# A change to a kernel

A Trainium2 kernel in raw Bass. Each change is traced through the code before it is run; then its result is given, and at the end why.

## The inputs

The reference program's inputs, by name, type and shape:

~~~text
x: float32 [8, 256, 128]
ctx_1024: float32 [8, 256, 128]
mask_BxS_ik0: int32 [8, 256]
mask_Bx1x1xS2_ff0: float32 [8, 1, 1, 256]
L0_ffn_W1: float32 [512, 128]
L0_ffn_b1: float32 [512]
L0_ffn_W2: float32 [128, 512]
L0_ffn_b2: float32 [128]
L1_xattn_Wq: float32 [128, 1024]
L1_xattn_Wkv: float32 [128, 2048]
L1_xattn_Wout: float32 [1024, 128]
L1_xattn_bout: float32 [128]
L1_ffn_bn_gamma: float32 [128]
L1_ffn_bn_beta: float32 [128]
L1_ffn_w_q: float32 [2048, 128]
L1_ffn_keys_p: float32 [8, 32, 2, 128]
L1_ffn_down: float32 [8192, 128]
L1_ffn_up: float32 [8192, 128]
L2_xattn_Wq: float32 [128, 128]
L2_xattn_bq: float32 [128]
L2_xattn_Wk: float32 [128, 128]
L2_xattn_bk: float32 [128]
L2_xattn_Wv: float32 [128, 128]
L2_xattn_bv: float32 [128]
L2_xattn_Wo: float32 [128, 128]
L2_xattn_bo: float32 [128]
L2_ffn_w_red: float32 [128, 16]
L2_ffn_wg: float32 [8, 16]
L2_ffn_W1: float32 [8, 128, 256]
L2_ffn_b1: float32 [8, 256]
L2_ffn_W2: float32 [8, 256, 128]
L2_ffn_b2: float32 [8, 128]
L3_xattn_Wq: float32 [128, 1024]
L3_xattn_Wk: float32 [128, 1024]
L3_xattn_Wv: float32 [128, 1024]
L3_xattn_Wo: float32 [1024, 128]
L3_ffn_gate_w: float32 [8, 128]
L3_ffn_we_gate: float32 [8, 128, 128]
L3_ffn_we_up: float32 [8, 128, 128]
L3_ffn_we_down: float32 [8, 128, 128]
L3_ffn_ws_gate: float32 [256, 128]
L3_ffn_ws_up: float32 [256, 128]
L3_ffn_ws_down: float32 [128, 256]
~~~

## The kernel

This version passes the check below. Parts that the changes do not touch are left out, as marked.

~~~python
from contextlib import ExitStack
import concourse.bass as bass
from concourse import mybir
from concourse.alu_op_type import AluOpType as ALU
ACT = mybir.ActivationFunctionType
AX = mybir.AxisListType.X
F32 = mybir.dt.float32
BF16 = mybir.dt.bfloat16
I32 = mybir.dt.int32
U32 = mybir.dt.uint32
P = 128
D = 128
BATCH, SEQ = 8, 256
TOKENS = BATCH * SEQ
TILES = TOKENS // P
TPB = SEQ // P
HEADS = 16
PAIRS = HEADS // 2
STEPS = PAIRS // 2
BIG = 3.0e38
GROUP = 512
GROUPS = TOKENS // GROUP
TPG = GROUP // P
EPS = 1e-5
# ... lines 25 to 31 stand in the diff
    layer.ctx, layer.xn, layer.ln, layer.stat, layer.stages = c["ctx"], c["xn"], c["ln"], c["stat"], c["stages"]
class Wide:
    def __init__(self, kind, base, number):
        self.kind, self.wide, self.number = kind, True, number
        take_counts(self, base)
        self.pairs = number * BATCH * PAIRS
        self.batches, self.values = number * BATCH, number * BATCH * 4
        self.after = dict(base, ctx=base["ctx"] + BATCH, xn=base["xn"] + TPB * BATCH, ln=base["ln"] + BATCH,
                          stat=base["stat"] + 7 * BATCH, stages=base["stages"] + 1)
class Narrow:
    def __init__(self, kind, base, number):
        self.kind, self.wide, self.number = kind, False, number
        take_counts(self, base)
        self.after = dict(base, ctx=base["ctx"] + (BATCH if kind == "raw" else 0), xn=base["xn"] + TPB * BATCH, ln=base["ln"] + BATCH,
                          stat=base["stat"] + 7 * BATCH, stages=base["stages"] + 1)
    def g(self, b):
        return BATCH * self.number + b
    def lns(self, m):
        return BATCH * self.number + m + 1
def known_below(g, n):
    return isinstance(g, int) and g < n
def build(nc, w, out, layers):
    with ExitStack() as ctx:
        def sb(name, shape, dt=F32):
            return ctx.enter_context(nc.sbuf_tensor("sb_" + name, shape, dt))
        def sem(name):
            return ctx.enter_context(nc.semaphore(name))
        x = sb("x", [P, TILES, D])
        xn_all = sb("xn_all", [P, TILES, D])
        xnT_all = sb("xnT_all", [P, TOKENS])
        ident = sb("ident", [P, P])
        identB = sb("identB", [P, P], BF16)
        triB = sb("triB", [P, 2, P], BF16)
        onesB = sb("onesB", [P, P], BF16)
        headmask = sb("headmask", [P, HEADS])
        stats = sb("stats", [P, TILES, 6])
        mv = sb("mv", [P, TILES, 2])
# ... lines 69 to 75 stand in the diff
        ctxT_in = sb("ctxT_in", [P, SEQ])
        ctxT = sb("ctxT", [P, SEQ])
        xn = sb("xn", [P, TPB, D])
        xnT = sb("xnT", [P, SEQ])
        QT = sb("QT", [P, PAIRS, SEQ])
        KM = sb("KM", [P, PAIRS, 2, SEQ])
        VP = sb("VP", [P, TPB, HEADS, P])
        both = sb("both", [P, 4096])
        OT = sb("OT", [P, PAIRS, SEQ])
        flat_pt = (both[:, 0:2048], both[:, 2048:4096], KM[:].rearrange("p a b c -> p (a b c)")[:, 0:2048],
                   KM[:].rearrange("p a b c -> p (a b c)")[:, 2048:4096])
        KMS = QT[:, 0:4, :]
        KV = QT[:, 4:8, :].rearrange("p (b f) n -> p b f n", b=2)
        QA, OTN = OT[:, 0:4, :], OT[:, 4:8, :].rearrange("p a b -> p (a b)")
        flat_vp = VP[:].rearrange("p a b c -> p (a b c)")
        XA = flat_vp[:, 0:2048].rearrange("p (b i s d) -> p b i s d", b=2, i=TPB, s=4)
        VPN = flat_vp[:, 2048:4096].rearrange("p (b t s r c) -> p b t s r c", b=2, t=TPB, s=4, r=4)
# ... lines 93 to 99 left out
        QK = KM
        PRW = both[:].rearrange("p (g h i k) -> p g h i k", g=4, h=2, i=TPB)
        PTW = QT[:].rearrange("p a b -> p (a b)").rearrange("p (g h i q) -> p g h i q", g=2, h=2, i=TPB)
        VW = VP[:].rearrange("p a b c -> p (a b c)")[:, 0:2048].rearrange("p (i n) -> p i n", i=TPB)
# ... lines 104 to 107 left out
        rowmask = sb("rowmask", [P, TILES], I32)
# ... lines 109 to 116 left out
        WO3 = sb("WO3", [P, PAIRS, D])
        WQ2, WK2, WV2, WO2 = (sb(n, [P, D]) for n in ("WQ2", "WK2", "WV2", "WO2"))
        bq2, bk2 = (sb(n, [P, 1]) for n in ("bq2", "bk2"))
        bo1, bo2, bq2row = (sb(n, [P, D]) for n in ("bo1", "bo2", "bq2row"))
        bv2 = sb("bv2", [P, D])
        psum = ctx.enter_context(nc.psum_tensor("bank", [P, 8 * GROUP], F32))
        bank = [psum[:, i * GROUP:(i + 1) * GROUP] for i in range(8)]
        x_in, x_rest_in = sem("x_in"), sem("x_rest_in")
        const_in = sem("const_in")
        rowmask_in, keymask_in = sem("rowmask_in"), sem("keymask_in")
        rowpen_ready = sem("rowpen_ready")
        w_in = [sem(f"w_in{i}") for i in range(8)]
        ctx_in, nat_in, ctx_all_in = sem("ctx_in"), sem("nat_in"), sem("ctx_all_in")
        pre_done, pre_out = sem("pre_done"), sem("pre_out")
        n_half, n_copied = sem("n_half"), sem("n_copied")
        out_done = sem("out_done")
        setup_done = sem("setup_done")
# ... lines 134 to 140 stand in the diff
        n_ln, n_xnT, n_kq, n_kq_out, n_vq = sem("n_ln"), sem("n_xnT"), sem("n_kq"), sem("n_kq_out"), sem("n_vq")
        n_km, n_ka, n_xa, n_vp, n_masks = sem("n_km"), sem("n_ka"), sem("n_xa"), sem("n_vp"), sem("n_masks")
        n_s, n_max, n_t, n_qa, n_st = sem("n_s"), sem("n_max"), sem("n_t"), sem("n_qa"), sem("n_st")
        n_exp, n_av, n_ot, n_back = sem("n_exp"), sem("n_av"), sem("n_ot"), sem("n_back")
        n_inv, n_fin, n_out = sem("n_inv"), sem("n_fin"), sem("n_out")
        n_biased, n_added, n_added0 = sem("n_biased"), sem("n_added"), sem("n_added0")
        wq_ready = sem("wq_ready")
        w_scores, w_pen, w_neg, w_exp = sem("w_scores"), sem("w_pen"), sem("w_neg"), sem("w_exp")
        w_turn = sem("w_turn")
        w_inv, w_norm, w_turned = sem("w_inv"), sem("w_norm"), sem("w_turned")
        w_pt = [sem("w_pt0"), sem("w_pt1")]
        w_av, w_ot = sem("w_av"), sem("w_ot")
        w_qk, w_qk_out, w_v, w_v_out = sem("w_qk"), sem("w_qk_out"), sem("w_v"), sem("w_v_out")
        w_ln, w_ln_out, w_out, w_added = sem("w_ln"), sem("w_ln_out"), sem("w_out"), sem("w_added")
# ... lines 155 to 175 stand in the diff
        for kind in kinds[:layers]:
            if kind.startswith("ffn"):
                plan.append(FeedForward(kind, now))
            elif kind in ("rows", "keys"):
                plan.append(Wide(kind, now, ("rows", "keys").index(kind)))
# ... lines 181 to 187 stand in the diff
                A.zeros = zeros
        ctxT_v = w["ctxT"]
        ctxN_v = w["ctx"]
        ffn = feed_forward(nc, ctx, sb, sem, S, w)
        keys_all = ffn.WKQ[:].rearrange("p a b -> p (a b)")
        block = ctx.enter_context(nc.Block())
        layer_of = {k: i for i, k in enumerate(kinds)}
        weights = {"rows": (WQ1, WK1, WV1, WO1), "keys": (WQ3, WK3, WV3, WO3), "bias": (WQ2, WK2, WV2, WO2)}
        @block.sync
        def _(sp):
            sp.dma_start(x[:, 0:TPB, :], w["x"][:, 0:TPB, :]).then_inc(x_in, 16)
            sp.dma_start(ctxT_in[:], ctxT_v[:, 0:SEQ]).then_inc(ctx_in, 16)
            for dst, name in ((headmask, "headmask"), (ident, "ident"), (identB, "identB"), (triB, "triB")):
                sp.dma_start(dst[:], w[name]).then_inc(const_in, 16)
            sp.dma_start(x[:, TPB:TILES, :], w["x"][:, TPB:TILES, :]).then_inc(x_rest_in, 16)
            sp.dma_start(ctxN, ctxN_v[0]).then_inc(nat_in, 16)
            ffn.loads(sp, "ffn0")
# ... lines 205 to 214 left out
            for A in layers_attn:
                more = A is not layers_attn[-1]
                if A.kind == "keys":
                    sp.wait_ge(ffn.lnT_done, 3 * GROUPS)
                    sp.dma_start(keymask, w["keymask"].broadcast_to([P, TOKENS])).then_inc(keymask_in, 16)
                if A.kind == "bias":
                    sp.wait_ge(stage_done, A.stages - 1)
# ... lines 222 to 232 left out
                if A is layers_attn[0]:
                    for kind, pairs in layer_weights:
                        if kind.startswith("ffn"):
                            ffn.loads(sp, kind)
# ... lines 237 to 241 left out
            for kind, pairs in layer_weights:
                sp.wait_ge(w_in[layer_of[kind]], 16 * (len(pairs) or ffn.n_loads(kind)))
            sp.wait_ge(w_in[1], 16 * ffn.n_loads("ffn0"))
# ... lines 245 to 247 left out
            if plan[-1].kind == "ffn3":
                for g in range(GROUPS):
                    sp.wait_ge(ffn.added[3], g + 2)
                    tiles = slice(TPG * g, TPG * g + TPG)
                    sp.dma_start(out[:, tiles, :], x[:, tiles, :]).then_inc(out_done, 16)
                sp.wait_ge(out_done, 16 * GROUPS)
            else:
                sp.wait_ge(stage_done, len(plan))
# ... lines 256 to 267 left out
        def narrow_tensor(pe, A):
            WQ, WK, WV, WO = weights.get(A.kind, (None,) * 4)
            biased_kind = A.kind == "bias"
            def turn_norm(m):
                pe.wait_ge(xn_ready, A.xn + TPB * m + TPB)
# ... lines 273 to 336 left out
            def turn_queries(b):
# ... lines 338 to 341 left out
                for half_ in range(2):
                    for s in range(2):
                        for i in range(TPB):
                            at = s * SEQ + (0 if i == 1 else P)
                            last = pe.transpose(bank[4 + half_][:, at:at + P], XA[:, b % 2, i, 2 * half_ + s, :],
# ... lines 347 to 396 left out
            def turn_back(b, half_):
                pe.wait_ge(n_ot, 2 * A.g(b) + half_ + 1)
                pe.wait_ge(n_exp, 3 * A.g(b) + 3)
                for s in range(2):
                    for i in range(TPB):
                        at = (2 * half_ + s) * SEQ + (0 if i == 1 else P)
                        to = s * SEQ + i * P
                        last = pe.transpose(bank[6 + half_][:, to:to + P], OTN[:, at:at + P], ident[:])
# ... lines 405 to 407 left out
            if A.stages:
                pe.wait_ge(stage_done, A.stages)
            else:
                pe.wait_ge(const_in, 16 * 4)
            pe.wait_ge(zeros_done, A.zeros)
# ... lines 413 to 455 left out
        def narrow_scalar(act, A):
# ... lines 457 to 485 left out
            def copy_half(n, k):
                at = 3 * A.g(n) + k
                act.wait_ge(n_s, at + 1)
                if 3 * n + k >= 2:
                    act.wait_ge(n_max, at - 1)
                act.activation(halves[:, at % 2, :], psum[:, 2 * GROUP:4 * GROUP], ACT.Copy).then_inc(n_copied, 1)
# ... lines 492 to 511 left out
            if A.stages:
                act.wait_ge(stage_done, A.stages)
# ... lines 514 to 539 left out
        def narrow_vector(dve, A, following):
            biased_kind = A.kind == "bias"
            def normalise(m):
                dve.wait_ge(newton_step, LN_CHAIN * (A.ln + m + 1))
# ... lines 544 to 547 left out
                for i in range(TPB):
                    dve.tensor_scalar(xn[:, i, :], x[:, TPB * m + i, :], mv[:, i, 0:1], rstd[:, i:i + 1],
                                      ALU.subtract, ALU.mult).then_inc(xn_ready, 1)
# ... lines 551 to 553 left out
            def queries(m):
# ... lines 555 to 557 left out
                for i in range(TPB):
                    last = dve.tensor_tensor(own_queries(m, i),
                                             bank[2][:, SEQ + i * P:SEQ + (i + 1) * P].rearrange(
                                                 "p (r s c) -> p r s c", r=4, s=4),
                                             bq2row[:].rearrange("p (r s c) -> p r s c", r=4, s=4), ALU.add)
                last.then_inc(n_xa, 1)
            def add_out(b, where):
# ... lines 565 to 567 left out
                dve.tensor_tensor(xb, where[:, 0:SEQ].rearrange("p (i d) -> p i d", i=TPB), xb, ALU.add)\
                   .then_inc(n_added, 1)
            def maxima(n, k):
                at = 3 * A.g(n) + k
                dve.wait_ge(n_s, at + 1)
# ... lines 573 to 575 left out
                dve.wait_ge(n_copied, at + 1)
                reduce_half(n, k, 2, halves[:, at % 2, :]).then_inc(n_max, 1)
# ... lines 578 to 588 left out
            def finish(b, half_):
# ... lines 590 to 597 left out
                for s in range(2):
                    last = dve.tensor_tensor(own[:, 2 * half_ + s], src[:, s, :, :, 0:8],
                                             inv[:, s].unsqueeze(3).broadcast_to([P, TPB, 4, 8]), ALU.mult)
                last.then_inc(n_fin, 1)
            if not A.stages:
# ... lines 603 to 605 left out
                dve.tensor_reduce(slabmask[:], headmask[:].rearrange("p (r s) -> p s r", s=4), AX, ALU.add)\
                   .then_inc(n_masks, 1)
                dve.tensor_reduce(oneat[:], ident[:].rearrange("p (r c) -> p c r", c=32)[:, 0:32:16, :], AX, ALU.add)\
                   .then_inc(n_masks, 1)
                dve.wait_ge(n_masks, 2)
                dve.tensor_scalar(notat[:], oneat[:], -1.0, 1.0, ALU.mult, ALU.add).then_inc(n_masks, 1)
# ... lines 612 to 614 left out
            dve.wait_ge(zeros_done, A.zeros)
# ... lines 616 to 642 left out
            if biased_kind:
                for back in range(BATCH - 3, BATCH):
                    add_out(back, bank[2 + back % 2])
                    if back == BATCH - 2 and following:
                        dve.wait_ge(n_added, back + 1)
                        ffn.early_stats(dve, following)
                dve.wait_ge(n_added, BATCH)
            else:
                if following:
                    dve.wait_ge(n_added0, BATCH - 1)
                    ffn.early_stats(dve, following)
                dve.wait_ge(n_added0, BATCH)
            dve.nop().then_inc(stage_done, 1)
        def narrow_pool(pool, A):
            biased_kind = A.kind == "bias"
            def key_forms(m):
# ... lines 659 to 665 left out
                for s in range(4):
                    last = pool.tensor_scalar(KMS[:, s, :], src, slabmask[:, s:s + 1], zero1[:],
                                              ALU.mult, ALU.add)
# ... lines 669 to 671 left out
                for half_ in range(2):
                    at = 1 - half_
                    last = pool.tensor_scalar(KV[:, m % 2, half_, :], src, notat[:, at:at + 1], oneat[:, at:at + 1],
                                              ALU.mult, ALU.add)
                last.then_inc(n_ka, 1)
            def own_parts(m):
                pool.wait_ge(xn_ready, A.xn + TPB * m + TPB)
# ... lines 679 to 683 left out
            def own_values(m):
# ... lines 685 to 689 left out
                    pool.wait_ge(n_av, 2 * A.g(m - 2) + 2)
                for kt in range(TPB):
                    to = VPN[:, m % 2, kt, :, :, 0:8].rearrange("p s r c -> p r s c")
                    if biased_kind:
                        last = pool.tensor_tensor(to, values_all[:, TPB * m + kt, :].rearrange(
                            "p (r s c) -> p r s c", r=4, s=4),
                            bv2[:].rearrange("p (r s c) -> p r s c", r=4, s=4), ALU.add)
                    else:
                        last = pool.tensor_copy(to, ctxN[:, kt, :].rearrange("p (r s c) -> p r s c", r=4, s=4))
                last.then_inc(n_vp, 1)
            def bias_residual(m):
                pool.wait_ge(xn_ready, A.xn + TPB * m + TPB)
                xb = x[:, TPB * m:TPB * m + TPB, :]
                pool.tensor_tensor(xb, xb, bo2[:].unsqueeze(1).broadcast_to([P, TPB, D]), ALU.add).then_inc(n_biased, 1)
            def add_heads(b):
                pool.wait_ge(n_fin, 2 * A.g(b) + 2)
# ... lines 706 to 716 stand in the diff
                pool.wait_ge(w_in[layer_of[A.kind]], 16 * 9)
                key_forms(0)
                bias_residual(0)
            else:
                key_forms(0)
                own_parts(0)
            own_values(0)
# ... lines 724 to 730 stand in the diff
                        bias_residual(m)
                    key_forms(m)
                    own_values(m)
                if b >= 0 and not biased_kind:
                    add_heads(b)
        def clear(pool, A):
            pool.memset(VP[:], 0.0).then_inc(zeros_done, 1)
            pool.wait_ge(zeros_done, A.zeros - 1)
            pool.memset(VPN[:].rearrange("p b t s r c -> p (b t s r) c")[:, :, 8:9], 1.0).then_inc(zeros_done, 1)
        def wide_parts(eng, step):
            for u in range(STEPS):
                step("first", 0, u)
            with eng.Fori(1, BATCH - 1) as b:
                for u in range(STEPS):
                    step("loop", b, u)
            for u in range(STEPS):
                step("last", BATCH - 1, u)
# ... lines 748 to 751 left out
        def wide_tensor(pe, A):
# ... lines 753 to 757 left out
            def norm(b):
                pe.wait_ge(xn_ready, A.xn + TPB * b + TPB)
# ... lines 760 to 840 left out
            def step(part, b, u):
                more, behind = part != "last", part != "first"
# ... lines 843 to 868 left out
            pe.wait_ge(stage_done, A.stages)
# ... lines 870 to 875 left out
            wide_parts(pe, step)
# ... lines 877 to 882 left out
        def wide_scalar(act, A):
# ... lines 884 to 914 left out
            def step(part, b, u):
                more, behind = part != "last", part != "first"
# ... lines 917 to 930 left out
            act.wait_ge(stage_done, A.stages)
            queries_keys(0, 1)
            wide_parts(act, step)
# ... lines 934 to 938 left out
        def wide_vector(dve, A, following):
# ... lines 940 to 946 left out
            def normalise(b):
                dve.wait_ge(newton_step, LN_CHAIN * (A.ln + b + 1))
                for i in range(TPB):
                    dve.tensor_scalar(xn[:, i, :], x[:, TPB * b + i, :], mv[:, i, 0:1], rstd[:, i:i + 1],
                                      ALU.subtract, ALU.mult).then_inc(xn_ready, 1)
# ... lines 952 to 965 left out
            def add_out(b):
# ... lines 967 to 970 left out
                dve.tensor_tensor(xb, bank[7][:, 0:SEQ].rearrange("p (i d) -> p i d", i=TPB), xb, ALU.add)\
                   .then_inc(w_added, 1)
            def maxima(b, t):
# ... lines 974 to 982 left out
                for i in range(TPB):
                    mask = pen[:, i:i + 1].broadcast_to([P, SEQ]) if A.kind == "rows" else pen[:]
                    for h in range(2):
                        dve.tensor_tensor_reduce(PRW[:, t % 4, h, i, :], s[:, h, i, :], mask, -1.0, BIG, ALU.add,
# ... lines 987 to 998 left out
            def step(part, b, u):
                more, behind = part != "last", part != "first"
# ... lines 1001 to 1029 left out
            if A.kind == "rows":
                dve.wait_ge(rowmask_in, 16)
                dve.tensor_scalar(rowpen[:], rowmask[:], -1.0, PENALTY, ALU.add, ALU.mult).then_inc(rowpen_ready, 1)
# ... lines 1033 to 1037 left out
            norm_out(0)
            queries_keys(0, 0)
            values(0, 0)
            wide_parts(dve, step)
            last_b = BATCH - 1
            copy_pt(last_b, 6)
            copy_pt(last_b, 7)
            if following:
                ffn.early_stats(dve, following)
            add_out(last_b)
            dve.wait_ge(w_added, A.batches + BATCH)
            dve.nop().then_inc(stage_done, 1)
        def wide_pool(pool, A):
            def step(part, b, u):
                for t in (2 * u, 2 * u + 1):
                    pool.wait_ge(w_inv, A.pairs + PAIRS * b + t + 1)
                    for i in range(TPB):
# ... lines 1055 to 1068 stand in the diff
        @block.tensor
        def _(pe):
            for A in plan:
                if isinstance(A, Wide):
                    wide_tensor(pe, A)
                elif isinstance(A, Narrow):
                    narrow_tensor(pe, A)
                else:
                    ffn.tensor(pe, A)
        @block.scalar
        def _(act):
            for A in plan:
                if isinstance(A, Wide):
                    wide_scalar(act, A)
                elif isinstance(A, Narrow):
                    narrow_scalar(act, A)
                else:
                    ffn.scalar(act, A)
        def norm_stats(dve, A, b):
            base = A.stat + 7 * b
            for i in range(TPB):
                dve.bn_stats(stats[:, i, :], x[:, TPB * b + i, :]).then_inc(stat_step, 1)
            dve.wait_ge(stat_step, base + 2)
            own_wait(dve)
# ... lines 1093 to 1099 stand in the diff
        def start_vector(dve, A):
            if A.kind != "bias":
                take_context(dve, A, 0)
            norm_stats(dve, A, 0)
        @block.vector
        def _(dve):
            ffn.setup_vector(dve)
            for A, following in zip(plan, plan[1:] + [None]):
                if isinstance(A, Wide):
                    wide_vector(dve, A, following)
                elif isinstance(A, Narrow):
# ... lines 1111 to 1131 stand in the diff
                pool.wait_ge(w_in[layer_of[A.kind]], 16 * WIDE_LOADS[A.kind])
                pool.tensor_scalar(wq[:], wq[:], 64 ** -0.5, 1.0, ALU.mult, ALU.mult).then_inc(wq_ready, 1)
            else:
                clear(pool, A)
        @block.gpsimd
        def _(pool):
            for A, following in zip(plan, plan[1:] + [None]):
                if isinstance(A, Wide):
                    wide_pool(pool, A)
# ... lines 1141 to 1147 stand in the diff
        take_counts(self, base)
        self.index = int(kind[3:])
        norms = 3 if kind == "ffn1" else 2
        self.after = dict(base, xn=base["xn"] + TILES, ln=base["ln"] + norms,
                          stat=base["stat"] + 2 * TILES + 6 + (GROUPS + 4 if norms == 3 else 0),
                          stages=base["stages"] + 1)
EARLY = TILES - TPB
NE_USED = 1024
CHUNKS = NE_USED // P
PK_HEADS, NK, TOPK = 8, 32, 8
BANDS = ((0, 1, 8, 0), (1, 2, 4, 8), (2, 4, 2, 12), (4, 8, 1, 16))
CANDIDATES = 20
EXPERTS = 8
CAPACITY = 640
# ... lines 1162 to 1170 stand in the diff
    abssum = sb("abssum", [P, 2])
    onesF = sb("onesF", [P, P])
    half, neghalf = sb("half", [P, 2]), sb("neghalf", [P, 2])
    above, below = OT[:, 0:2, :].rearrange("p a b -> p (a b)"), OT[:, 2:4, :].rearrange("p a b -> p (a b)")
    absjunk = OT[:, 4:6, :].rearrange("p a b -> p (a b)")
    hidden = QT[:].rearrange("p a b -> p (a b)").rearrange("p (s n) -> p s n", s=4)
    WKQ, keysT = sb("WKQ", [P, 16, P]), sb("keysT", [P, 512])
    AK = QT[:, 0:2, :].rearrange("p a b -> p (a b)")
    downT, up = sb("downT", [P, NE_USED]), sb("up", [P, CHUNKS, D])
    gamma, beta = sb("gamma", [P, 1]), sb("beta", [P, 1])
    bnstats, bnmv = sb("bnstats", [P, GROUPS, 6]), sb("bnmv", [P, 2])
    bn_a, bn_c = sb("bn_a", [P, 1]), sb("bn_c", [P, 1])
    xbT = QT[:, 2, :].rearrange("p (a b) -> p a b", a=2)
    sims = OT[:].rearrange("p a b -> p (a b)").rearrange("p (g n) -> p g n", g=4)
    top = sb("top", [P, 2, 16, TOPK])
    combos = QT[:, 4, 0:PK_HEADS * CANDIDATES].rearrange("p (h n) -> p h n", h=PK_HEADS)
    best = sb("best", [P, 2, PK_HEADS, TOPK])
    pairsum = KM[:].rearrange("p a b c -> p (a b c)").rearrange("p (r n) -> p r n", r=4)
    gated = both[:].rearrange("p (r n) -> p r n", r=4)
# ... lines 1190 to 1202 left out
    before = sb("before", [P, P], BF16)
    gt = {n: sb("g_" + n, [P, TILES, EXPERTS]) for n in ("lg", "m8", "e8", "idxf", "oh1", "oh2", "comb", "t1", "pre", "r")}
    idx8 = sb("idx8", [P, TILES, EXPERTS], U32)
# ... lines 1206 to 1209 left out
    act_ring = both[:, 0:2048].rearrange("p (r n) -> p r n", r=4)
    gated_ring = both[:, 2048:4096].rearrange("p (r n) -> p r n", r=4)
    shared_u = VP[:].rearrange("p a b c -> p (a b c)")[:, 0:2048].rearrange("p (r n) -> p r n", r=4)
    first_acts = [KM[:].rearrange("p a b c -> p (a b c)")[:, n * GROUP:(n + 1) * GROUP] for n in range(8)]
    first_acts += [VP[:].rearrange("p a b c -> p (a b c)")[:, n * GROUP:(n + 1) * GROUP] for n in range(8)]
    shared_out = OT[:].rearrange("p (g a) b -> p g (a b)", g=GROUPS)
# ... lines 1216 to 1245 left out
    sh_down, sh_out, sh_added = sem("sh_down"), sem("sh_out"), sem("sh_added")
    class Programs:
        pass
    F = Programs()
    F.lnT_done, F.added, F.WKQ, F.sums = lnT_done, added, WKQ, mixed
    lists = {
        "ffn0": ((W1T, "W1T"), (W2T, "W2T"), (b1c, "b1c"), (b2c, "b2c")),
        "ffn1": ((WKQ, "WKQ"), (keysT, "keysT"), (downT, "downT"), (up, "up"), (gamma, "gamma"), (beta, "beta")),
        "ffn2": ((F1, "F1"), (F2, "F2"), (f1b, "f1b"), (b2pad, "b2pad"), (wredT, "wredT"), (wg, "wg"),
                 (sel, "sel"), (iota8, "iota8")),
        "ffn3": ((gateW[:, 1, :], "gateW3"), (WG, "WG"), (WU, "WU"), (WD, "WD"), (SG, "SG"), (SU, "SU"), (SD, "SD"),
                 (before, "before")),
    }
    layer_no = {"ffn0": 1, "ffn1": 3, "ffn2": 5, "ffn3": 7}
    def loads(sp, kind):
        for dst, name in lists[kind]:
# ... lines 1262 to 1279 stand in the diff
                dve.tensor_scalar(xn_all[:, i, :], x[:, i, :], mv[:, i, 0:1], rstd[:, i:i + 1],
                                  ALU.subtract, ALU.mult).then_inc(xn_ready, 1)
    def norm_tensor(pe, A):
        for g in range(GROUPS):
            pe.wait_ge(xn_ready, A.xn + TPG * (g + 1))
            for i in range(TPG):
                last = pe.transpose(bank[g][:, i * P:(i + 1) * P], xn_all[:, TPG * g + i, :], ident[:])
            last.then_inc(lnT_done, 1)
    def norm_scalar(act, A):
        for g in range(GROUPS):
            act.wait_ge(lnT_done, GROUPS * A.index + g + 1)
            act.activation(xnT_all[:, g * GROUP:(g + 1) * GROUP], bank[g][:], ACT.Copy).then_inc(xnT_ready, 1)
    def back_tensor(pe, A, g, home):
        pe.wait_ge(outT_ready[A.index], g + 1)
        pe.wait_ge(added[A.index], g + 1)
        for i in range(TPG):
            last = pe.transpose(home[:, i * P:(i + 1) * P], outT[:, i * P:(i + 1) * P], ident[:])
        last.then_inc(back_done[A.index], 1)
    def add_vector(dve, A, g, home):
# ... lines 1299 to 1302 left out
        dve.tensor_tensor(xg, home[:].rearrange("p (i d) -> p i d", i=TPG), xg, ALU.add).then_inc(added[A.index], 1)
    def known_zero(g):
        return isinstance(g, int) and g == 0
    def groups(eng, body):
        body(0)
        with eng.Fori(1, GROUPS) as g:
            body(g)
    def with_adds(dve, A, home, body, before_last):
# ... lines 1311 to 1313 left out
        add_vector(dve, A, GROUPS - 1, home)
    def tensor0(pe, A):
        pe.wait_ge(setup_done, 2)
# ... lines 1317 to 1320 left out
        def body(g):
            if known_zero(g):
                pe.wait_ge(xnT_ready, GROUPS * A.index + GROUPS)
# ... lines 1324 to 1339 left out
        back_tensor(pe, A, GROUPS - 1, bank[5])
# ... lines 1341 to 1357 left out
    def vector0(dve, A, before_last):
        def ternary():
            dve.wait_ge(abs_sum, 1)
            dve.tensor_scalar(half[:], bank[6][:, 0:2], 1.0 / (512 * D), 1e-8, ALU.mult, ALU.max)\
               .then_inc(scale_ready, 1)
            dve.wait_ge(scale_ready, 1)
            dve.tensor_scalar(neghalf[:], half[:], -0.5, None, ALU.mult).then_inc(scale_ready, 1)
            dve.wait_ge(scale_ready, 2)
            dve.tensor_scalar(half[:], half[:], 0.5, None, ALU.mult).then_inc(scale_ready, 1)
            dve.wait_ge(scale_ready, 3)
            for n, wt in enumerate((W1T, W2T)):
# ... lines 1369 to 1375 left out
                dve.tensor_tensor(wt[:], wt[:], below, ALU.add).then_inc(tern_step, 1)
# ... lines 1377 to 1383 left out
    def steps1(eng, step):
        far = TILES
        for t in range(TPG):
            step(t, far, t, t)
        with eng.Fori(1, GROUPS - 1) as g:
            for t in range(TPG):
                step(far, far, TPG * g + t, t)
        for t in range(TPG):
            step(far, TPG - 1 - t, TILES - TPG + t, t)
# ... lines 1393 to 1396 left out
    def tensor1(pe, A):
# ... lines 1398 to 1421 left out
        def step(first, last_, i, t):
# ... lines 1423 to 1445 left out
        pe.wait_ge(xnT_ready, GROUPS * A.index + GROUPS)
# ... lines 1447 to 1452 left out
        steps1(pe, step)
# ... lines 1454 to 1457 left out
    def scalar1(act, A):
# ... lines 1459 to 1482 left out
        def step(first, last_, i, t):
# ... lines 1484 to 1501 left out
        steps1(act, step)
    def pool1(pool, A):
        def step(first, last_, i, t):
            pool.wait_ge(sims_ready, i + 1)
            s = sims[:, t % 4, :].rearrange("p (h q k) -> p h q k", h=PK_HEADS, q=2)
            for h in range(PK_HEADS):
                if first > 0 or h >= 4:
                    pool.wait_ge(gated_ready, PK_HEADS * i + h - 3)
                dst = pairsum[:, h % 4, :].rearrange("p (i j) -> p i j", i=NK)
                pool.tensor_tensor(dst, s[:, h, 0, :].unsqueeze(2).broadcast_to([P, NK, NK]),
                                   s[:, h, 1, :].unsqueeze(1).broadcast_to([P, NK, NK]), ALU.add)\
                    .then_inc(sum_ready, 1)
        steps1(pool, step)
    def vector1(dve, A, before_last):
        norm_vector(dve, A)
        dve.wait_ge(xnT_ready, GROUPS * A.index + GROUPS)
        for g in range(GROUPS):
            dve.bn_stats(bnstats[:, g, :], xnT_all[:, g * GROUP:(g + 1) * GROUP]).then_inc(stat_step, 1)
        at = A.stat + 2 * TILES + 6
# ... lines 1521 to 1527 stand in the diff
        dve.tensor_tensor(bn_a[:], rstd[:, 0:1], gamma[:], ALU.mult).then_inc(bn_step, 1)
        dve.wait_ge(bn_step, 1)
        dve.tensor_tensor(bn_c[:], bnmv[:, 0:1], bn_a[:], ALU.mult).then_inc(bn_step, 1)
        dve.wait_ge(bn_step, 2)
        dve.tensor_tensor(bn_c[:], beta[:], bn_c[:], ALU.subtract).then_inc(bn_ready, 1)
        def tops(i, t, lo, hi):
            if lo == 0:
                dve.wait_ge(sims_ready, i + 1)
                S["own_wait"](dve)
            for n in range(lo, hi):
                dve.max(top[:, t % 2, n, :], sims[:, t % 4, n * NK:(n + 1) * NK]).then_inc(top_done, 1)
        def combine(i, t):
            dve.wait_ge(top_done, 16 * i + 16)
            pair = top[:, t % 2].rearrange("p (h q) k -> p h q k", q=2)
            for lo, hi, n, at in BANDS:
                dst = combos[:, :, at:at + (hi - lo) * n].rearrange("p h (a b) -> p h a b", b=n)
                dve.tensor_tensor(dst, pair[:, :, 0, lo:hi].unsqueeze(3).broadcast_to([P, PK_HEADS, hi - lo, n]),
                                  pair[:, :, 1, 0:n].unsqueeze(2).broadcast_to([P, PK_HEADS, hi - lo, n]), ALU.add)\
                   .then_inc(combos_done, 1)
        def bests(i, t, lo, hi):
            if lo == 0:
                dve.wait_ge(combos_done, len(BANDS) * (i + 1))
                S["own_wait"](dve, 1)
            for h in range(lo, hi):
                dve.max(best[:, t % 2, h, :], combos[:, h, :]).then_inc(best_done, 1)
        def mix(i, t):
            dve.wait_ge(wT_done, PK_HEADS * i + PK_HEADS)
            dve.wait_ge(act_ready[1], 2 * i + 2)
            for half_ in range(2):
                hg = HG[:, t % 2, 4 * half_:4 * half_ + 4, :]
                wt = bank[4 + half_][:].rearrange("p (c n) -> p c n", c=4)
                dve.tensor_tensor(hg, wt, hg, ALU.mult).then_inc(mixed, 1)
        def add_tile(i):
            dve.wait_ge(back_done[1], i + 1)
            xi = x[:, bass.ds(i, 1), :].rearrange("p a d -> p (a d)")
            dve.tensor_tensor(xi, bank[7][:, 0:D], xi, ALU.add).then_inc(added[1], 1)
        def step(first, last_, i, t):
            dve.wait_ge(best_done, PK_HEADS * i + PK_HEADS)
            for h in range(PK_HEADS):
# ... lines 1567 to 1570 left out
                dve.scalar_tensor_tensor(out=gated[:, h % 4, :], in0=pairsum[:, h % 4, :],
                                         scalar=best[:, t % 2, h, TOPK - 1:TOPK], in1=sig_bank(h),
                                         op0=ALU.is_ge, op1=ALU.mult).then_inc(gated_ready, 1)
# ... lines 1574 to 1588 left out
        steps1(dve, step)
# ... lines 1590 to 1600 left out
    def up3(pe, g, n):
        if known_zero(g) and n < 2:
            pe.wait_ge(sh_act, 2 * GROUPS - 1 + n)
# ... lines 1604 to 1635 left out
    def pool3(pool, A):
        def product(q):
# ... lines 1638 to 1640 left out
            pool.tensor_tensor(gated_ring[:, q % 4, :], shared_u[:, q % 4, :], act_ring[:, q % 4, :], ALU.mult)\
                .then_inc(sh_prod, 1)
        def add(g):
            pool.wait_ge(sh_out, g + 1)
            xg = x[:, TPG * g:TPG * g + TPG, :]
            pool.tensor_tensor(xg, xg, shared_out[:, g, :].rearrange("p (i d) -> p i d", i=TPG), ALU.add)\
                .then_inc(sh_added, 1)
        for q in range(2 * GROUPS):
            product(q)
            if q >= 5 and q % 2 == 1:
                add((q - 5) // 2)
        add(GROUPS - 2)
        add(GROUPS - 1)
    def gate_logits(pe, A):
        k = A.index - 2
        for i in range(TILES):
            if i % TPG == 0:
                pe.wait_ge(xnT_ready, GROUPS * A.index + i // TPG + 1)
# ... lines 1659 to 1686 left out
    def gate_vector(dve, A):
# ... lines 1688 to 1713 left out
        if k == 1:
            link(dve.tensor_tensor(oh2[:], wide(gt["idxf"][:, :, 1]), iota, ALU.is_equal))
            dve.tensor_tensor(picks[:], oh1[:], oh2[:], ALU.add).then_inc(count_done, 1)
        dve.wait_ge(gexp_done, k + 1)
        link(dve.tensor_reduce(gs["z"][:], e8[:], AX, ALU.add))
        link(dve.reciprocal(gs["zi"][:], gs["z"][:]))
        if k == 0:
            link(dve.tensor_tensor(comb[:], oh1[:], wide(gs["zi"][:]), ALU.mult))
        else:
            link(dve.tensor_tensor(gs["p1"][:], e8[:, :, 0], gs["zi"][:], ALU.mult))
            link(dve.tensor_tensor(gs["p2"][:], e8[:, :, 1], gs["zi"][:], ALU.mult))
            link(dve.tensor_tensor(gs["den"][:], gs["p1"][:], gs["p2"][:], ALU.add))
            link(dve.tensor_scalar(gs["den"][:], gs["den"][:], 1e-20, None, ALU.add))
            link(dve.reciprocal(gs["di"][:], gs["den"][:]))
            link(dve.tensor_tensor(gs["w1"][:], gs["p1"][:], gs["di"][:], ALU.mult))
            link(dve.tensor_tensor(gs["w2"][:], gs["p2"][:], gs["di"][:], ALU.mult))
            link(dve.tensor_tensor(oh1[:], oh1[:], wide(gs["w1"][:]), ALU.mult))
            link(dve.tensor_tensor(oh2[:], oh2[:], wide(gs["w2"][:]), ALU.mult))
            link(dve.tensor_tensor(comb[:], oh1[:], oh2[:], ALU.add))
# ... lines 1733 to 1736 left out
            link(dve.tensor_tensor(comb[:], comb[:], pre[:], ALU.mult))
# ... lines 1738 to 1755 left out
    def prepare_vector(dve):
        dve.wait_ge(w_in[5], 16 * len(lists["ffn2"]))
        dve.tensor_tensor(wsq[:], wg[:], wg[:], ALU.mult).then_inc(gate_w_step, 1)
        dve.wait_ge(gate_w_step, 1)
        dve.tensor_reduce(wnorm[:, 0:1], wsq[:], AX, ALU.add).then_inc(gate_w_step, 1)
# ... lines 1761 to 1765 left out
        dve.tensor_scalar(wgn[:], wg[:], wnorm[:, 3:4], None, ALU.mult).then_inc(gate_w_step, 2)
# ... lines 1767 to 1781 left out
    def tensor2(pe, A):
# ... lines 1783 to 1814 left out
        back_tensor(pe, A, GROUPS - 1, bank[7])
# ... lines 1816 to 1836 left out
    def vector2(dve, A, before_last):
# ... lines 1838 to 1840 left out
        def body(g):
            for n in range(16):
# ... lines 1843 to 1848 left out
                dve.tensor_tensor(gated_ring[:, n % 4, :], bank[4 + n // 2 % 2][:], acts, ALU.mult)\
# ... lines 1850 to 1853 left out
    def tensor3(pe, A):
# ... lines 1855 to 1870 left out
        pe.wait_ge(sh_out, GROUPS - 1)
# ... lines 1872 to 1875 left out
        def body(g):
            for n in range(EXPERTS):
                if known_zero(g) and n == 1:
                    pe.wait_ge(sh_out, GROUPS)
# ... lines 1880 to 1890 left out
        back_tensor(pe, A, GROUPS - 1, bank[7])
# ... lines 1892 to 1921 left out
    def vector3(dve, A, before_last):
# ... lines 1923 to 1925 left out
        def body(g):
            for n in range(EXPERTS):
# ... lines 1928 to 1934 left out
                dve.tensor_tensor(shared_u[:, n % 4, :], up_bank[:], act_ring[:, n % 4, :], ALU.mult)\
                   .then_inc(prod_step, 1)
                dve.wait_ge(prod_step, EXPERTS * g + n + 1)
                dve.wait_ge(bc_done[1], EXPERTS * g + n + 1)
                dve.tensor_tensor(gated_ring[:, n % 4, :], bank[4 + n % 2][:], shared_u[:, n % 4, :],
                                  ALU.mult).then_inc(gated_done[1], 1)
                if n == 1 and not known_zero(g):
                    add_vector(dve, A, g - 1, bank[7])
        with_adds(dve, A, bank[7], body, before_last)
    def setup_vector(dve):
        dve.memset(onesB[:], 1.0).then_inc(setup_done, 1)
        dve.memset(onesF[:], 1.0).then_inc(setup_done, 1)
    def tensor(pe, A):
        pe.wait_ge(stage_done, A.stages)
        {"ffn0": tensor0, "ffn1": tensor1, "ffn2": tensor2, "ffn3": tensor3}[A.kind](pe, A)
    def scalar(act, A):
        act.wait_ge(stage_done, A.stages)
        {"ffn0": scalar0, "ffn1": scalar1, "ffn2": scalar2, "ffn3": scalar3}[A.kind](act, A)
    def vector(dve, A, before_last):
# ... lines 1954 to 1966 stand in the diff
    F.early_stats = early_stats
    F.n_loads = lambda kind: len(lists[kind])
    F.loads, F.setup_vector, F.tensor, F.scalar, F.vector, F.pool = loads, setup_vector, tensor, scalar, vector, pool
    return F
def kernel(**inputs):
    import ml_dtypes
    import numpy as np
    import concourse.bacc as bacc
    from concourse.bass_utils import run_bass_kernel_spmd
    a, outs = lay_out(np, ml_dtypes, **{k: np.asarray(v) for k, v in inputs.items()})
    nc = bacc.Bacc("TRN2", target_bir_lowering=False, num_devices=1)
    w = {n: nc.dram_tensor("in_" + n, v.shape, mybir.dt.from_np(v.dtype), kind="ExternalInput").ap()
         for n, v in a.items()}
    out = nc.dram_tensor("out_x", outs, F32, kind="ExternalOutput").ap()
    build(nc, w, out, len(LAYERS))
    r = run_bass_kernel_spmd(nc, [{"in_" + n: v for n, v in a.items()}], core_ids=[0])
    y = r.results[0]["out_x"]
    return y.transpose(1, 0, 2).reshape(BATCH, SEQ, D)
def lay_out(np, ml_dtypes, **i):
# ... lines 1986 to 1990 left out
    sel = np.zeros((P, EXPERTS, P), np.float32)
    for e in range(EXPERTS):
        sel[[e, 32 + e, 64 + e], e, :] = 1.0
    b2pad = np.zeros((P, D), np.float32)
# ... lines 1995 to 2022 left out
        before=(np.arange(P)[:, None] < np.arange(P)[None, :]).astype(bf),
# ... lines 2024 to 2031 left out
~~~

## The check

Each version is built for the chip and then run in the instruction-level simulator with its race detector on. The run must end, and the outputs must be finite and agree with the reference within bounds. A version can fail by a data race, a semaphore race, a deadlock, NaN or inf, wrong values, a read of memory that it has not written, or a refusal by the build. The simulator fills memory that was never written with NaN and refuses most reads of bytes that still belong to an earlier tile.

## Change 1, to the kernel above

~~~diff
--- before.py
+++ after.py
@@ -25,7 +25,7 @@
 PENALTY = 1.0e6
 RSQRT_SEED = float(0x5F3759DF)
 NEWTON = 3
-LN_CHAIN = 4 * NEWTON
+LN_CHAIN = 1 + 3 * NEWTON
 WIDE_LOADS = {"rows": 5, "keys": 4}
 LAYERS = ["raw", "ffn0", "rows", "ffn1", "bias", "ffn2", "keys", "ffn3"]
 def take_counts(layer, c):
@@ -69,7 +69,6 @@
         veps = sb("veps", [P, TILES])
         vhalf = sb("vhalf", [P, TILES])
         vbits = sb("vbits", [P, TILES], U32)
-        c15 = sb("c15", [P, TILES])
         scratch = sb("scratch", [P, 2])
         rstd = sb("rstd", [P, TILES])
         ntmp = sb("ntmp", [P, TILES])
@@ -134,7 +133,6 @@
         zeros_done = sem("zeros_done")
         stage_done = sem("stage_done")
         stat_step = sem("stat_step")
-        seed_ready = sem("seed_ready")
         newton_step = sem("newton_step")
         xn_ready = sem("xn_ready")
         ctx_ready = sem("ctx_ready")
@@ -155,21 +153,29 @@
         biased = sem("biased")
         def own_wait(dve, cell=0):
             dve.memset(scratch[:, cell:cell + 1], 0.0)
-        def seed(dve, variance, lo, hi, at):
-            dve.tensor_scalar(veps[:, lo:hi], variance, EPS, None, ALU.add).then_inc(stat_step, 1)
+        def inverse_std(dve, variance, lo, hi, at, ln):
+            v, bits, y, a = (t[:, lo:hi] for t in (veps, vbits, rstd, ntmp))
+            dve.tensor_scalar(v, variance, EPS, None, ALU.add).then_inc(stat_step, 1)
             dve.tensor_scalar(vhalf[:, lo:hi], variance, EPS, -0.5, ALU.add, ALU.mult).then_inc(stat_step, 1)
             dve.wait_ge(stat_step, at + 2)
-            dve.tensor_scalar(vbits[:, lo:hi], veps[:, lo:hi].bitcast(U32), 1, None,
-                              ALU.logical_shift_right).then_inc(stat_step, 1)
+            dve.tensor_scalar(bits, v.bitcast(U32), 1, None, ALU.logical_shift_right).then_inc(stat_step, 1)
             dve.wait_ge(stat_step, at + 3)
-            dve.tensor_scalar(rstd[:, lo:hi].bitcast(I32), vbits[:, lo:hi], -1.0, RSQRT_SEED,
-                              ALU.mult, ALU.add).then_inc(seed_ready, 1)
+            dve.tensor_scalar(y.bitcast(I32), bits, -1.0, RSQRT_SEED, ALU.mult, ALU.add).then_inc(newton_step, 1)
+            step = LN_CHAIN * ln
+            for k in range(NEWTON):
+                dve.wait_ge(newton_step, step + 3 * k + 1)
+                dve.tensor_tensor(a, y, y, ALU.mult).then_inc(newton_step, 1)
+                dve.wait_ge(newton_step, step + 3 * k + 2)
+                dve.tensor_tensor(a, a, vhalf[:, lo:hi], ALU.mult).then_inc(newton_step, 1)
+                dve.wait_ge(newton_step, step + 3 * k + 3)
+                dve.scalar_tensor_tensor(out=y, in0=a, scalar=1.5, in1=y, op0=ALU.add, op1=ALU.mult)\
+                   .then_inc(newton_step, 1)
         S = dict(
             x=x, xn_all=xn_all, xnT_all=xnT_all, ident=ident, identB=identB, bank=bank, psum=psum, outT=outT, QT=QT, OT=OT,
-            both=both, KM=KM, VP=VP, stats=stats, mv=mv, veps=veps, vbits=vbits, rstd=rstd,
+            both=both, KM=KM, VP=VP, stats=stats, mv=mv, rstd=rstd,
             onesB=onesB, w_in=w_in, const_in=const_in, stat_step=stat_step,
-            seed_ready=seed_ready, newton_step=newton_step, xn_ready=xn_ready, stage_done=stage_done,
-            setup_done=setup_done, seed=seed, own_wait=own_wait)
+            newton_step=newton_step, xn_ready=xn_ready, stage_done=stage_done,
+            setup_done=setup_done, inverse_std=inverse_std, own_wait=own_wait)
         zero = {k: 0 for k in ("ctx", "xn", "ln", "stat", "stages")}
         kinds = LAYERS
         plan, now = [], zero
@@ -181,7 +187,7 @@
             else:
                 plan.append(Narrow(kind, now, ("raw", "bias").index(kind)))
             now = plan[-1].after
-        zeros = 2
+        zeros = 1
         for A in plan:
             if isinstance(A, Narrow):
                 zeros += 2
@@ -706,11 +712,9 @@
                 xb = x[:, TPB * b:TPB * b + TPB, :]
                 pool.tensor_tensor(xb, xb, heads_all[:, TPB * b:TPB * b + TPB, :], ALU.add).then_inc(n_added0, 1)
             if not A.stages:
-                pool.memset(c15[:], 1.5).then_inc(zeros_done, 1)
                 pool.memset(zero1[:], 0.0).then_inc(zeros_done, 1)
-                pool.wait_ge(zeros_done, 2)
+                pool.wait_ge(zeros_done, 1)
                 clear(pool, A)
-            rsqrt(pool, 0, TPB, A.ln)
             if not A.stages:
                 pool.wait_ge(n_masks, 3)
             if biased_kind:
@@ -724,7 +728,6 @@
             for b in narrow_steps():
                 m = b + 2
                 if m < BATCH:
-                    rsqrt(pool, 0, TPB, A.ln + m)
                     if not biased_kind:
                         own_parts(m)
                     else:
@@ -1055,14 +1058,11 @@
                         p = PRW[:, t % 4, :, i, :]
                         pool.tensor_tensor(p, p, winv[:, t % 4, :, i:i + 1].broadcast_to([P, 2, SEQ]),
                                            ALU.mult).then_inc(w_norm, 1)
-                if u == 0 and part != "last":
-                    rsqrt(pool, 0, TPB, A.ln + b + 1)
                 if u == 1 and A.kind == "rows":
                     pool.wait_ge(xn_ready, A.xn + TPB * b + TPB)
                     xb = x[:, bass.ds(TPB * b, TPB), :]
                     pool.tensor_tensor(xb, xb, bo1[:].unsqueeze(1).broadcast_to([P, TPB, D]), ALU.add)\
                         .then_inc(biased, 1)
-            rsqrt(pool, 0, TPB, A.ln)
             if A.kind == "rows":
                 pool.wait_ge(w_in[layer_of[A.kind]], 16 * WIDE_LOADS[A.kind])
             wide_parts(pool, step)
@@ -1093,7 +1093,7 @@
             for i in range(TPB):
                 dve.bn_aggr(mv[:, i, :], stats[:, i, :]).then_inc(stat_step, 1)
             dve.wait_ge(stat_step, base + 4)
-            seed(dve, mv[:, 0:TPB, 1], 0, TPB, base + 4)
+            inverse_std(dve, mv[:, 0:TPB, 1], 0, TPB, base + 4, A.ln + b)
         def take_context(dve, A, b):
             dve.wait_ge(ctx_in, 16 * (A.ctx + b + 1))
             dve.tensor_copy(ctxT[:], ctxT_in[:]).then_inc(ctx_ready, 1)
@@ -1111,21 +1111,6 @@
                     narrow_vector(dve, A, following)
                 else:
                     ffn.vector(dve, A, lambda: following and start_vector(dve, following))
-        def rsqrt(pool, lo, hi, ln, rounds=range(NEWTON)):
-            step = LN_CHAIN * ln
-            if 0 in rounds:
-                pool.wait_ge(seed_ready, ln + 1)
-            y, a = rstd[:, lo:hi], ntmp[:, lo:hi]
-            for k in rounds:
-                if k:
-                    pool.wait_ge(newton_step, step + 4 * k)
-                pool.tensor_tensor(a, y, y, ALU.mult).then_inc(newton_step, 1)
-                pool.wait_ge(newton_step, step + 4 * k + 1)
-                pool.tensor_tensor(a, a, vhalf[:, lo:hi], ALU.mult).then_inc(newton_step, 1)
-                pool.wait_ge(newton_step, step + 4 * k + 2)
-                pool.tensor_tensor(a, a, c15[:, lo:hi], ALU.add).then_inc(newton_step, 1)
-                pool.wait_ge(newton_step, step + 4 * k + 3)
-                pool.tensor_tensor(y, y, a, ALU.mult).then_inc(newton_step, 1)
         def ready_next(pool, A):
             if A.wide:
                 wq = weights[A.kind][0]
@@ -1141,7 +1126,7 @@
                 elif isinstance(A, Narrow):
                     narrow_pool(pool, A)
                 else:
-                    ffn.pool(pool, A, rsqrt, lambda: following and ready_next(pool, following))
+                    ffn.pool(pool, A, lambda: following and ready_next(pool, following))
 class FeedForward:
     def __init__(self, kind, base):
         self.kind = kind
@@ -1162,9 +1147,9 @@
 def feed_forward(nc, ctx, sb, sem, S, w):
     x, xn_all, xnT_all, ident, identB = (S[n] for n in ("x", "xn_all", "xnT_all", "ident", "identB"))
     bank, outT, QT, OT, both, KM, VP = (S[n] for n in ("bank", "outT", "QT", "OT", "both", "KM", "VP"))
-    stats, mv, veps, vbits, rstd = (S[n] for n in ("stats", "mv", "veps", "vbits", "rstd"))
+    stats, mv, rstd = (S[n] for n in ("stats", "mv", "rstd"))
     onesB, w_in, const_in, psum = S["onesB"], S["w_in"], S["const_in"], S["psum"]
-    stat_step, seed_ready, newton_step, xn_ready = (S[n] for n in ("stat_step", "seed_ready", "newton_step", "xn_ready"))
+    stat_step, newton_step, xn_ready = (S[n] for n in ("stat_step", "newton_step", "xn_ready"))
     stage_done, setup_done = S["stage_done"], S["setup_done"]
     W1T, W2T = sb("W1T", [P, 512]), sb("W2T", [P, 512])
     b1c, b2c = sb("b1c", [P, 4]), sb("b2c", [P, 1])
@@ -1262,18 +1247,18 @@
             sp.dma_start(dst if name == "gateW3" else dst[:], w[name]).then_inc(w_in[layer_no[kind]], 16)
     def weights_in(eng, A):
         eng.wait_ge(w_in[layer_no[A.kind]], 16 * len(lists[A.kind]))
-    def tile_stats(dve, lo, hi, at):
+    def tile_stats(dve, lo, hi, at, ln):
         for i in range(lo, hi):
             dve.bn_stats(stats[:, i, :], x[:, i, :]).then_inc(stat_step, 1)
         dve.wait_ge(stat_step, at + hi - lo)
         for i in range(lo, hi):
             dve.bn_aggr(mv[:, i, :], stats[:, i, :]).then_inc(stat_step, 1)
         dve.wait_ge(stat_step, at + 2 * (hi - lo))
-        S["seed"](dve, mv[:, lo:hi, 1], lo, hi, at + 2 * (hi - lo))
+        S["inverse_std"](dve, mv[:, lo:hi, 1], lo, hi, at + 2 * (hi - lo), ln)
     def early_stats(dve, A):
-        tile_stats(dve, 0, EARLY, A.stat)
+        tile_stats(dve, 0, EARLY, A.stat, A.ln)
     def norm_vector(dve, A):
-        tile_stats(dve, EARLY, TILES, A.stat + 2 * EARLY + 3)
+        tile_stats(dve, EARLY, TILES, A.stat + 2 * EARLY + 3, A.ln + 1)
         for n, (lo, hi) in enumerate(((0, EARLY), (EARLY, TILES))):
             dve.wait_ge(newton_step, LN_CHAIN * (A.ln + n + 1))
             for i in range(lo, hi):
@@ -1521,7 +1506,7 @@
         dve.wait_ge(stat_step, at + GROUPS)
         dve.bn_aggr(bnmv[:], bnstats[:].rearrange("p g s -> p (g s)")).then_inc(stat_step, 1)
         dve.wait_ge(stat_step, at + GROUPS + 1)
-        S["seed"](dve, bnmv[:, 1:2], 0, 1, at + GROUPS + 1)
+        S["inverse_std"](dve, bnmv[:, 1:2], 0, 1, at + GROUPS + 1, A.ln + 2)
         prepare_vector(dve)
         dve.wait_ge(newton_step, LN_CHAIN * (A.ln + 3))
         weights_in(dve, A)
@@ -1954,13 +1939,10 @@
         {"ffn0": vector0, "ffn1": vector1, "ffn2": vector2, "ffn3": vector3}[A.kind](dve, A, before_last)
         dve.wait_ge(added[A.index], TILES if A.kind == "ffn1" else GROUPS + 1)
         dve.nop().then_inc(stage_done, 1)
-    def pool(pool_, A, rsqrt, clear_next):
-        rsqrt(pool_, 0, EARLY, A.ln)
-        rsqrt(pool_, EARLY, TILES, A.ln + 1)
+    def pool(pool_, A, clear_next):
         pool_.wait_ge(stage_done, A.stages)
         clear_next()
         if A.kind == "ffn1":
-            rsqrt(pool_, 0, 1, A.ln + 2)
             pool1(pool_, A)
         if A.kind == "ffn3":
             pool3(pool_, A)
~~~

### Trace

1. Hunks in order.
 - `LN_CHAIN` goes from 12 to 10; `c15` and the semaphore `seed_ready` disappear.
 - `seed` becomes `inverse_std` on the Vector engine, touching `veps`, `vhalf`, `vbits`, `rstd`, `ntmp`, `stat_step`, `newton_step`. `S` loses `veps`, `vbits`, `seed_ready`.
 - `zeros` starts at 1 instead of 2. `narrow_pool` loses the `c15` memset and two `rsqrt` calls, and its wait on `zeros_done` is now 1.
 - `wide_pool` loses two `rsqrt` calls. `norm_stats` passes `A.ln + b`. The Pool function `rsqrt` is deleted and `ffn.pool` loses that argument.
 - `tile_stats`, `early_stats`, `norm_vector`, `vector1` pass `ln`, `ln`, `ln + 1`, `ln + 2`. The FFN `pool` loses three `rsqrt` calls.

2. Does the chain length match 10? With step = 10·ln, the seed `.then_inc(newton_step, 1)` gives step+1. For k=0 the waits are step+1, +2, +3 and the results step+2, +3, +4. For k=1 the first wait is step+4, the value k=0 left. For k=2 the waits are +7, +8, +9 and the last write gives step+10. That equals 1 + 3·3, and the consumer waits `LN_CHAIN * (A.ln + m + 1)`, that is 10 for the first norm and 20 for the second. The counts agree.

3. Is `stat_step` still counted right? `inverse_std` adds three (`v`, `vhalf`, `bits`), as `seed` did. A narrow or wide norm has 2 + 2 + 3 = 7 against `7 * BATCH` per layer. Early stats have 14 + 14 + 3 = 31, and `norm_vector` starts at `A.stat + 2 * EARLY + 3` = +31, adding 2 + 2 + 3 = 7, so 38 = 2·16 + 6. In `vector1`, 4 + 1 + 3 = 8 = `GROUPS + 4`. Nothing drifts.

4. Are the `ln` numbers handed out in issue order? Raw takes 0..7. `early_stats` of ffn0 takes 8 and `norm_vector` 9; rows takes 10..17; ffn1 takes 18, 19, 20; bias starts at 21 by `start_vector`. The base counts `ln + BATCH` and `ln + norms` match. The calls inside narrow and wide loops are left out, but `stat_step` already numbers them by b.

5. Could a wait be met by the wrong increments? All increments are now on the Vector queue. At ffn0, chain 8 issues its tenth increment and chain 9's seed may follow without a `newton_step` wait between. Chain 9's first wait is 91, and exactly 91 increments have been issued by then, so it needs each one. The later wait for 90 in `norm_vector` comes after chain 9's waits up to 99 have passed, so only chain 9's last increment can be outstanding. No threshold is ambiguous.

6. Does same-engine dependence remain uncovered? The Trainium skill's Vector page says the drain does not make a read-after-write safe and that a semaphore does. Here `bits` reads `v` after `wait_ge(stat_step, at + 2)`, which covers `vhalf` too. The seed reads `bits` after at + 3. `a = y*y` waits for the seed; `a*vhalf` waits for `a`; the fused op waits for that; the next `y*y` waits for `y`. Rewriting `a` in round k+1 also follows the completed read by round k's fused op. `normalise` waits for the tenth increment. Every link has its wait.

7. Can the next norm overwrite a live `rstd` or `vhalf`? The final read of `vhalf` completes before the wait step+9 releases the fused op, so later writes are behind it. `rstd` is read by `normalise` on the same queue, and the next norm's `stat_step` waits cover that read before its seed is written; the seed was written by that engine before too. Early columns 0:14 and late 14:16 are disjoint in `rstd` and `ntmp`. In `vector1`, column 0 is reused only after `wait_ge(xnT_ready, GROUPS * A.index + GROUPS)`, hence after all normalised tiles. The old second engine on these buffers is gone, which removes a hazard.

8. Is the arithmetic and legality right? `vhalf` = -(var+eps)/2, so `(a + 1.5) * y` is y(1.5 - 0.5·v·y²), the same step as the former add and multiply. `scalar_tensor_tensor` is already used on this engine, here with an immediate and fp32 SBUF inputs starting at partition 0. The in-place `out=y, in1=y` has identical patterns. The Vector page allows fp32 immediates as scalar operands.

9. Do the `zeros_done` counts follow? `zero1` gives 1 and the wait is 1. Raw has `A.zeros` = 3: `VP` gives 2, the wait is `A.zeros - 1` = 2, and the ones give 3. Bias has 5: 4, wait 4, 5. Printed waits in the tensor and vector programs use `A.zeros`. Lines 603-605 and 612-614 are not shown.

10. Which orderings went with the Pool waits? The removed blocks waited for `seed_ready` and `newton_step`.
 - Narrow loop: `own_parts(m)` and `bias_residual(m)` come first and themselves wait `xn_ready`, which follows the whole chain m.
 - Narrow start: `key_forms(0)` now begins without the seed of norm 0. For raw, `n_masks` 3 and `zero1` are waited for, and nothing earlier used its output. For bias, the old seed came before ffn1's `stage_done` but after the Vector engine's earlier work there, so it also ordered ffn1's users of `QT`; the `gated_ready` waits in `pool1` already order them. The wait inside `key_forms` is not shown.
 - Wide: each step begins with `wait_ge(w_inv, ...)`, and the `x` bias add waits `xn_ready`. It touches tiles of b only, while norm b+1 reads other tiles.

11. Does the FFN Pool program run too early? It now reaches `pool_.wait_ge(stage_done, A.stages)` directly. For ffn1 the following `clear` writes `VP`, whose last reader in rows (`VW`) is finished before rows' `dve.wait_ge(w_added, ...)` and its `stage_done`. `pool1` still waits `sims_ready`, and `add` in `pool3` waits `sh_out`, which needs normalised and transposed tiles. The lost seed wait was not the protection.

12. Could it hang, or miss a name? The Vector engine waits only on its own earlier instructions in the chain, and no remaining printed line waits on `seed_ready`. No printed use of `c15`, `rsqrt`, or of `veps`/`vbits` inside `feed_forward` remains. SBUF shrinks by 64 bytes per partition.

13. Weighing: no fault was found in the printed lines. The riskiest new access is the in-place write of `y` read by `normalise`, closed by `dve.wait_ge(newton_step, LN_CHAIN * (A.ln + m + 1))` with exactly ten increments. The remaining doubt is in unseen waits of `key_forms` and unseen uses of removed names. The forecast is a pass.

Verdict before the run: it passes the check (chance of passing: 90 in 100).

### Result

The version passed the check. It also gave the right result on a Trainium2 chip.

## Why change 1 passed

A near version produced NaN or inf:

~~~text
NonfiniteError: sb_bnstats has 2 nonfinite elements, 0.06510416666666666%
~~~

From that version to this one:

~~~diff
--- before.py
+++ after.py
@@ -25,5 +25,6 @@
 PENALTY = 1.0e6
 RSQRT_SEED = float(0x5F3759DF)
-LN_CHAIN = 2
+NEWTON = 3
+LN_CHAIN = 1 + 3 * NEWTON
 WIDE_LOADS = {"rows": 5, "keys": 4}
 LAYERS = ["raw", "ffn0", "rows", "ffn1", "bias", "ffn2", "keys", "ffn3"]
@@ -67,4 +68,6 @@
         mv = sb("mv", [P, TILES, 2])
         veps = sb("veps", [P, TILES])
+        vhalf = sb("vhalf", [P, TILES])
+        vbits = sb("vbits", [P, TILES], U32)
         scratch = sb("scratch", [P, 2])
         rstd = sb("rstd", [P, TILES])
@@ -152,15 +155,20 @@
             dve.memset(scratch[:, cell:cell + 1], 0.0)
         def inverse_std(dve, variance, lo, hi, at, ln):
-            v, y, a = veps[:, lo:hi], rstd[:, lo:hi], ntmp[:, lo:hi]
+            v, bits, y, a = (t[:, lo:hi] for t in (veps, vbits, rstd, ntmp))
             dve.tensor_scalar(v, variance, EPS, None, ALU.add).then_inc(stat_step, 1)
-            dve.tensor_scalar(y, variance, EPS, -0.5, ALU.add, ALU.mult).then_inc(stat_step, 1)
+            dve.tensor_scalar(vhalf[:, lo:hi], variance, EPS, -0.5, ALU.add, ALU.mult).then_inc(stat_step, 1)
             dve.wait_ge(stat_step, at + 2)
-            dve.tensor_tensor(a, y, y, ALU.mult).then_inc(stat_step, 1)
+            dve.tensor_scalar(bits, v.bitcast(U32), 1, None, ALU.logical_shift_right).then_inc(stat_step, 1)
             dve.wait_ge(stat_step, at + 3)
-            dve.scalar_tensor_tensor(out=a, in0=a, scalar=-0.5, in1=v, op0=ALU.mult, op1=ALU.mult)\
-               .then_inc(newton_step, 1)
-            dve.wait_ge(newton_step, LN_CHAIN * ln + 1)
-            dve.scalar_tensor_tensor(out=y, in0=a, scalar=1.5, in1=y, op0=ALU.add, op1=ALU.mult)\
-               .then_inc(newton_step, 1)
+            dve.tensor_scalar(y.bitcast(I32), bits, -1.0, RSQRT_SEED, ALU.mult, ALU.add).then_inc(newton_step, 1)
+            step = LN_CHAIN * ln
+            for k in range(NEWTON):
+                dve.wait_ge(newton_step, step + 3 * k + 1)
+                dve.tensor_tensor(a, y, y, ALU.mult).then_inc(newton_step, 1)
+                dve.wait_ge(newton_step, step + 3 * k + 2)
+                dve.tensor_tensor(a, a, vhalf[:, lo:hi], ALU.mult).then_inc(newton_step, 1)
+                dve.wait_ge(newton_step, step + 3 * k + 3)
+                dve.scalar_tensor_tensor(out=y, in0=a, scalar=1.5, in1=y, op0=ALU.add, op1=ALU.mult)\
+                   .then_inc(newton_step, 1)
         S = dict(
             x=x, xn_all=xn_all, xnT_all=xnT_all, ident=ident, identB=identB, bank=bank, psum=psum, outT=outT, QT=QT, OT=OT,
~~~

The place most easily broken is the numerics of the rewritten chain, because `inverse_std` has only `NEWTON = 3` rounds and depends wholly on where `y` starts. The deciding rule follows from the update in the code: a round `y(1.5 - 0.5·v·y²)` is sure to lead to 1/√v only from a positive start below √(3/v), and three rounds bring it close, in general, only from a start near 1/√v. The line that keeps it right is `dve.tensor_scalar(y.bitcast(I32), bits, -1.0, RSQRT_SEED, ALU.mult, ALU.add)`, fed by the shifted bits of `v`. Each later operand has its own `newton_step` wait, and 1 + 3·3 = 10 increments match `LN_CHAIN`.

The near version had consistent counts (`LN_CHAIN = 2`, two `newton_step` increments) but no such seed. It started from `y` = -0.5·(variance + EPS) and took one round. By hand, v = 1 gives -0.6875 where 1 is wanted; v = 10 gives 617.5 where about 0.316 is wanted. The result grows like v⁴/16 for large v, so normalised values and the residual can grow from layer to layer. Likely that overflowed by ffn1, where `bn_stats` fills `bnstats`. The message fits that buffer: 128·4·6 = 3072 elements, and 2 of them are 0.0651%. It does not name the instruction that first overflowed.

The trace in hindsight. The forecast was right. Step 8 decided it, with the counts of step 2: the update is algebraically the old one, and the seed expression is unchanged. Step 8 did not ask whether three rounds from that seed converge; the near version, with neither that seed nor three rounds, fell on convergence. Recounted: 31 + 7 = 38 for `stat_step`, first wait 91 and last wait 99 in chain 9, `zeros_done` 3 and 5. Step 10's bias start rested on the left-out waits of `key_forms`, and step 12's removed names on unseen lines. The pass settles that these raise no fault in the simulator; the chip run gave the right result but does not exclude a rare ordering.

To carry over. When a Newton reciprocal square root is moved or fused, check that its start still lies near 1/√v for the variances met and that enough rounds follow, besides recounting the semaphore steps.
